# A change to a kernel

A Trainium2 kernel in raw Bass. Each change is traced through the code before it is run; then its result is given, and at the end why.

## The inputs

From the reference program:

~~~python
kernel_name = 'mk_vit_tower_cls_d1_tok_img1024_r4_4e689e'
~~~

The reference program's inputs, by name, type and shape:

~~~text
x: float32 [128, 3, 168, 168]
cls_tok: float32 [1, 1, 256]
L0_tok_pixel_masks: float32 [4, 1, 168, 168]
L0_tok_conv_w: float32 [256, 3, 14, 14]
L0_tok_class_emb: float32 [256]
L0_tok_la_ln_q_g: float32 [256]
L0_tok_la_ln_q_b: float32 [256]
L0_tok_la_wq: float32 [256, 256]
L0_tok_la_ln_kv_g: float32 [256]
L0_tok_la_ln_kv_b: float32 [256]
L0_tok_la_wkv: float32 [256, 512]
L0_tok_la_proj_w: float32 [256, 256]
L0_tok_la_proj_b: float32 [256]
L0_tok_ga_ln_q_g: float32 [256]
L0_tok_ga_ln_q_b: float32 [256]
L0_tok_ga_wq: float32 [256, 256]
L0_tok_ga_ln_kv_g: float32 [256]
L0_tok_ga_ln_kv_b: float32 [256]
L0_tok_ga_wkv: float32 [256, 512]
L0_tok_ga_proj_w: float32 [256, 256]
L0_tok_ga_proj_b: float32 [256]
L0_tok_mod_w: float32 [256, 256]
L0_tok_mod_b: float32 [256]
L0_ffn_w_router: float32 [256, 16]
L0_ffn_w_fc: float32 [16, 256, 128]
L0_ffn_w_gate: float32 [16, 256, 128]
L0_ffn_w_proj: float32 [16, 128, 256]
~~~

## The kernel

This version passes the check below. Parts that the changes do not touch are left out, as marked.

~~~python
from contextlib import ExitStack
import concourse.bass as bass
from concourse import mybir
F32 = mybir.dt.float32
I32 = mybir.dt.int32
F32R = mybir.dt.float32r
ALU = mybir.AluOpType
ACT = mybir.ActivationFunctionType
AX_X = mybir.AxisListType.X
P = 128
EPS = 1e-5
IMGS, CH, IMG, PS, CS = 128, 3, 168, 14, 3
C = 256
HEADS, DH = 8, 32
SIDE = IMG // PS // CS
WIN = SIDE * SIDE
KEYS = CS * CS
PIX = CH * PS * PS
KFULL = PIX // P
KREST = PIX - KFULL * P
KPAD = -(-KREST // 16) * 16
GI = 8
NG = IMGS // GI
GW = GI * WIN
GT = GW * KEYS
BLKS = ((0, 44 * KEYS), (44 * KEYS, 42 * KEYS), (86 * KEYS, 42 * KEYS))
NB = len(BLKS)
NPR = 3 * (KFULL + 1)
CONV_C, CONV_D = 40, 21
TW = P // KEYS
TT = TW * KEYS
NTT = -(-GW // TW)
W0 = [min(TW * t, GW - TW) for t in range(NTT)]
TH = NTT * HEADS
QUADS = [range(i, min(i + 4, NTT)) for i in range(0, NTT, 4)]
SCALE = C ** -0.5
TOK = WIN + 2
TI = 7
R = TI * TOK
NT = -(-IMGS // TI)
LASTR = (IMGS - (NT - 1) * TI) * TOK
E, CAP, H = 16, 2, 128
TS = TI * CAP
SLOTS = NT * TS
ES = E * TS
EH = ES // 2
NEG = 1e30
COLS = ("la_ln_q_g", "la_ln_q_b", "la_ln_kv_g", "la_ln_kv_b", "la_proj_b",
        "ga_ln_q_g", "ga_ln_q_b", "ga_ln_kv_g", "ga_ln_kv_b", "class_emb")
def tower(nc, a, out):
    with ExitStack() as ctx:
        stack = ctx
        def sb(name, shape, dt=F32):
            return stack.enter_context(nc.sbuf_tensor(name, shape, dt))
        def sem(name):
            return ctx.enter_context(nc.semaphore(name))
        scratch = nc.dram_tensor("tower_rows", [IMGS * TOK, C], F32, kind="Internal").ap()
        scratch_img = scratch.rearrange("(b t) c -> b t c", t=TOK)
        ident = sb("ident", [P, P])
        mean_ones = sb("mean_ones", [P, P])
# ... lines 61 to 69 left out
        router = sb("router", [P, 2, E])
        col_vectors = sb("col_vectors", [P, len(COLS), 2])
        cols = {n: col_vectors[:, i, :] for i, n in enumerate(COLS)}
        KEPT_ROWS = ("mod_b", "class_emb", "ga_proj_b")
# ... lines 74 to 116 left out
        with ExitStack() as stack:
# ... lines 118 to 123 left out
            SETUP_ROWS = ("la_ln_kv_g", "ga_ln_kv_g")
# ... lines 125 to 137 left out
        h_rows = sb("h_rows", [P, NT, C])
        n_rows = sb("n_rows", [P, NT, C])
        logit = sb("logit", [P, NT, E])
        hot = sb("hot", [P, 2, NT, E])
        gt1 = sb("gt1", [P, NT, E])
        gt2 = sb("gt2", [P, NT, E])
        gt3 = sb("gt3", [P, NT, E])
        take = sb("take", [P, NT * E, CAP])
        give = sb("give", [P, NT * E, CAP])
        gcol = sb("gcol", [P, NT])
        stat6 = sb("stat6", [P, NT, 6])
        row_mv = sb("row_mv", [P, NT, 2])
        row_var = sb("row_var", [P, NT])
        s_slots = sb("s_slots", [P, 4, R])
        soft2 = sb("soft2", [P, 4, 3])
        nt_t = sb("nt_t", [P, 2, 2, R])
        disp = sb("disp", [P, 2, E, TI, CAP])
        comb = sb("comb", [P, 2, E, TI, CAP])
        comb_t = sb("comb_t", [P, 2, 2, R])
        o_rows = sb("o_rows", [P, 2, 2, C])
        hid = sb("hid", [P, 2, 2, SLOTS])
        y_rows = sb("y_rows", [P, 2, C])
        ps = ctx.enter_context(nc.psum_tensor("ps", [P, 8, 512], F32))
# ... lines 161 to 178 left out
        cls_exp, cls_moved, cls_gathered = sem("cls_exp"), sem("cls_moved"), sem("cls_gathered")
        ffn_in, pad_zero = sem("ffn_in"), sem("pad_zero")
        h_in = [sem(f"h_in_{i}") for i in range(3)]
        lot_known = sem("lot_known")
        rows_normal = sem("rows_normal")
        rows_turned, rows_moved = sem("rows_turned"), sem("rows_moved")
        sums_done, sums_masked, max_found = sem("sums_done"), sem("sums_masked"), sem("max_found")
        exped, inverted, weighted = sem("exped"), sem("inverted"), sem("weighted")
        mixed, added = sem("mixed"), sem("added")
        logits_done, logits_moved = sem("logits_done"), sem("logits_moved")
        p2v = sem("p2v")
        gate_exp, ranked = sem("gate_exp"), sem("ranked")
        disp_made, disp_done, disp_moved = sem("disp_made"), sem("disp_done"), sem("disp_moved")
# ... lines 192 to 197 left out
        def mpn(ap):
            return ap.rearrange("(m p) n -> p m n", p=P)
        LASTW = GW - W0[-2]
        CTX_FILLS = ((0, 0), (0, 1), (0, 2), (1, 0), (1, 1))
        NR = 11
        PF, PM, PT = 5, 5, 4
        AF, AM, AT = 5, 1, 4
        RED_HAT = 1 + 5 + NR + 1
        DF = RED_HAT + 2
        QUAD0 = 4 * 2 + 1
        SCORED = NTT + 2 * len(QUADS) + 5 + NR + 1
        SUBTRACTED = SCORED + 2
        SOFTMAXED = SUBTRACTED + 3
        SPREAD = SOFTMAXED + 2
        DM = SPREAD
        LOCAL, PATCHED = 1, 7
        DT = 8
        W_SPLIT = 4
        SQ_DONE = 4 + 2 * 5 + 2 + 2 + 3
        QHAT_DONE = SQ_DONE + 1 + NR + 3
        GQ_DONE = QHAT_DONE + HEADS
        SETUP_V = GQ_DONE + 2
        CLASS_V = SETUP_V + NR
        MASKS = 8 + 8 + 2 + E
        W_DMAS = 2 + 8 + len(KEPT_ROWS) + len(SETUP_ROWS) + 1
        LOTS = (range(0, 4), range(4, 11), range(11, NT))
        LN2_DONE = 2 * NT + len(LOTS) * (1 + NR) + 2 * NT + 1 + NR
        GATE_MAX = LN2_DONE + 2
        HOT_DONE = GATE_MAX + 4 + 5 + 1 + 5
        def cls_ctx_move(move, k, *args):
            move(ctxv[:, k // 2, :, 64 * (k % 2):64 * (k % 2) + 64].rearrange("p h (g b) -> p g h b", b=GI),
                 ps[:, 1 + k, :].rearrange("p (g h b) -> p g h b", g=NG // 2, h=HEADS), *args).then_inc(cls_moved, 1)
# ... lines 230 to 232 left out
        def _(sp):
            def load(g, j):
                c, n = BLKS[j]
                if not isinstance(g, int) or g >= 1:
                    sp.wait_ge(lo_made, g * NB - NB + j + 1)
                src = a["x"][g] if isinstance(g, int) else a["x"][bass.ds(g, 1)].rearrange("o k t -> (o k) t")
                sp.dma_start(x_raw[:, 0:KFULL, c:c + n],
                             src[0:KFULL * P, c:c + n].rearrange("(k p) t -> p k t", p=P)).then_inc(raw_in[j], 16)
                sp.dma_start(x_raw[0:KPAD, KFULL, c:c + n], src[KFULL * P:KFULL * P + KPAD, c:c + n])\
                    .then_inc(raw_in[j], 16)
            def store(g):
                sp.wait_ge(dve_tail, g * DT + PATCHED)
                sp.dma_start(scratch_img[bass.ds(g * GI, GI), 1:1 + WIN, :], patch[:, :]).then_inc(patch_out, 16)
            for j in range(NB):
                load(0, j)
            sp.dma_start(scratch_img[:, 0:1, :], a["cls_tok"].broadcast_to([IMGS, 1, C])).then_inc(patch_out, 16)
            for g in (1, 2, 3):
                for j in range(NB):
                    load(g, j)
            with sp.Fori(1, NG - 3) as g:
                store(g - 1)
                for j in range(NB):
                    load(g + 3, j)
            for g in range(NG - 3, NG + 1):
                store(g - 1)
                if g == NG - 1:
                    sp.wait_ge(conv_done, NG * 2 * NB)
                    sp.dma_start(w_gate[:, :, :, :], a["w_gate"].rearrange("e (m p) h -> p e m h", p=P))\
                        .then_inc(ffn_in, 16)
                    sp.dma_start(w_fc[:, :, :, :], a["w_fc"].rearrange("e (m p) h -> p e m h", p=P))\
                        .then_inc(ffn_in, 16)
                    sp.dma_start(w_proj[:, :, :], a["w_proj"].rearrange("e h c -> h e c")).then_inc(ffn_in, 16)
            sp.wait_ge(pre_v, CLASS_V + 9)
            sp.wait_ge(patch_out, 16 + 16 * NG)
            sp.dma_start(scratch_img[:, 1 + WIN, :], patch[:, :]).then_inc(cls_out, 16)
            sp.wait_ge(cls_out, 16)
            sp.wait_ge(pad_zero, 1)
            for i, lot in enumerate(LOTS):
                for t in lot:
                    n = R if t < NT - 1 else LASTR
                    sp.dma_start(h_rows[0:n, t, :], scratch[t * R:t * R + n, :]).then_inc(h_in[i], 16)
            for t in range(NT):
                sp.wait_ge(y_made, t + 1)
                n = R if t < NT - 1 else LASTR
                sp.dma_start(out[t * R:t * R + n, :], y_rows[0:n, t % 2, :]).then_inc(out_sem[t % 2], 16)
            sp.wait_ge(out_sem[0], 16 * ((NT + 1) // 2))
            sp.wait_ge(out_sem[1], 16 * (NT // 2))
        @block.gpsimd
        def _(pool):
            pool.memset(ident[:, :], 0.0).then_inc(masks_made, 1)
            pool.memset(mean_ones[:, :], 1.0 / C).then_inc(masks_made, 1)
            for m in (own_window, own_image, own_seq, same_seq):
                pool.memset(m[:, :], 1.0).then_inc(masks_made, 1)
            pool.memset(gq_block[:, :, :], 0.0).then_inc(masks_made, 1)
            n = 7
            pool.wait_ge(masks_made, n)
            pool.affine_select(out=ident[:, :], in_=ident[:, :], compare_op=ALU.not_equal, fill=1.0, base=0,
                               pattern=[[-1, P]], channel_multiplier=1).then_inc(masks_made, 1)
            n += 1
            for m, size, pat in ((own_window, KEYS, [[-KEYS, TW]]), (own_image, WIN, [[-WIN, GI]]),
                                 (own_seq, TOK, [[-TOK, TI]]), (same_seq, TOK, [[-TOK, TI], [0, TOK]])):
                up = [[-s, k] for s, k in pat]
                pool.affine_select(out=m[:, :], in_=m[:, :], compare_op=ALU.is_ge, fill=0.0, base=0,
                                   pattern=pat, channel_multiplier=1).then_inc(masks_made, 1)
                n += 1
                pool.wait_ge(masks_made, n)
                pool.affine_select(out=m[:, :], in_=m[:, :], compare_op=ALU.is_ge, fill=0.0, base=size - 1,
                                   pattern=up, channel_multiplier=-1).then_inc(masks_made, 1)
                n += 1
                pool.wait_ge(masks_made, n)
            pool.affine_select(out=earlier[:, :], in_=same_seq[:, :], compare_op=ALU.is_ge, fill=0.0, base=-1,
                               pattern=[[1, R]], channel_multiplier=-1).then_inc(masks_made, 1)
            pool.tensor_scalar(neg_mask[:, :], same_seq[:, :], -1.0, NEG, ALU.add, ALU.mult).then_inc(masks_made, 1)
            for e in range(E):
                pool.memset(rank_w[:, e:e + 1], float(E - e)).then_inc(masks_made, 1)
            n += 2 + E
            assert n == MASKS
            def split_lo(g, j):
                c, n = BLKS[j]
                pool.wait_ge(hi_made, g * NB + j + 1)
                pool.tensor_tensor(x_lo[:, 0:KFULL, c:c + n], x_raw[:, 0:KFULL, c:c + n],
                                   x_hi[:, 0:KFULL, c:c + n].bitcast(F32), ALU.subtract)
                pool.tensor_tensor(x_lo[0:KREST, KFULL, c:c + n], x_raw[0:KREST, KFULL, c:c + n],
                                   x_hi[0:KREST, KFULL, c:c + n].bitcast(F32), ALU.subtract).then_inc(lo_made, 1)
            for j in range(NB):
                split_lo(0, j)
            with pool.Fori(1, NG) as g:
                for j in range(NB):
                    split_lo(g, j)
            pool.wait_ge(pre_v, CLASS_V + 9)
            pool.memset(h_rows[:, NT - 1, :], 0.0).then_inc(pad_zero, 1)
            for i, lot in enumerate(LOTS):
                pool.wait_ge(lot_known, i + 1)
                for t in lot:
                    pool.tensor_scalar(n_rows[0:R, t, :], h_rows[0:R, t, :], row_mv[0:R, t, 0:1], gcol[0:R, t:t + 1],
                                       ALU.subtract, ALU.mult).then_inc(rows_normal, 1)
        @block.scalar
        def _(act):
            act.dma_start(w_conv[:, 0:KFULL, :], a["conv_w"][0:KFULL * P, :].rearrange("(k p) c -> p k c", p=P))\
# ... lines 332 to 341 left out
            def split_hi(g, j):
                c, n = BLKS[j]
                act.wait_ge(raw_in[j], g * 32 + 32)
                if not isinstance(g, int) or g >= 1:
                    act.wait_ge(conv_done, g * 2 * NB - 2 * NB + 2 * j + 2)
                act.activation(x_hi[:, 0:KFULL, c:c + n], x_raw[:, 0:KFULL, c:c + n], ACT.Copy)
                act.activation(x_hi[0:KREST, KFULL, c:c + n], x_raw[0:KREST, KFULL, c:c + n], ACT.Copy)\
                    .then_inc(hi_made, 1)
            def conv_move(g, slot, n):
                c, w = BLKS[n // 2]
                act.wait_ge(conv_done, g * 2 * NB + n + 1)
                act.activation(pe_t[:, slot, n % 2, c:c + w], ps[:, n % 2, 0:w], ACT.Copy).then_inc(conv_moved, 1)
            def front(g):
                act.wait_ge(pe_front, g * PF + 2)
                for m in range(2):
                    act.activation(red_hat_t[:, m, :], ps[:, 3, P * m:P * m + P], ACT.Identity,
                                   bias=cols["la_ln_q_b"][:, m:m + 1], scale=cols["la_ln_q_g"][:, m:m + 1])\
                        .then_inc(act_front, 1)
                act.wait_ge(pe_front, g * PF + 3)
                act.activation(q_t[:, :, :], ps[:, 2, 0:C], ACT.Copy).then_inc(act_front, 1)
            def front_keys(g):
                for i, j in enumerate((0, 2)):
                    act.wait_ge(pe_front, g * PF + 4 + i)
                    act.activation(qk[:, :, j:HEADS:4, :],
                                   ps[:, j, :].rearrange("p (m h w) -> p m h w", m=2, h=2), ACT.Copy)\
                        .then_inc(act_front, 1)
            def tail_a(g):
                act.wait_ge(pe_tail, g * PT + 2)
                for m in range(2):
                    act.activation(lo_part[:, m, :], ps[:, 7, P * m:P * m + P], ACT.Identity,
                                   bias=cols["la_proj_b"][:, m:m + 1]).then_inc(act_tail, 1)
            def tail_b(g):
                act.wait_ge(pe_tail, g * PT + 3)
                act.activation(lo_all[:, bass.ds(g, 1), :], ps[:, 6, C:2 * C], ACT.Copy).then_inc(group_kept, 1)
# ... lines 376 to 443 left out
            for m in range(2):
                act.activation(agg_t[:, m, :], ps[:, 5, P * m:P * m + P], ACT.Identity,
                               bias=gv_bias[:, m:m + 1]).then_inc(cls_gathered, 1)
            def rows_move(i, t):
                act.wait_ge(rows_turned, i * NT + t + 1)
                act.activation(nt_t[:, t % 2, :, :], ps[:, t % 2, 0:2 * R], ACT.Copy).then_inc(rows_moved, 1)
            rows_move(0, 0)
            rows_move(0, 1)
            for i in range(NT + 1):
                if i + 2 < NT:
                    rows_move(0, i + 2)
                if i < NT:
                    act.wait_ge(max_found, i + 1)
                    act.activation(s_slots[0:R, i % 4, :], s_slots[0:R, i % 4, :], ACT.Exp,
                                   bias=soft2[0:R, i % 4, 0:1], accum_out=soft2[0:R, i % 4, 1:2]).then_inc(exped, 1)
                if i >= 1:
                    t = i - 1
                    act.wait_ge(inverted, t + 1)
                    act.activation(s_slots[0:R, t % 4, :], s_slots[0:R, t % 4, :], ACT.Copy,
                                   scale=soft2[0:R, t % 4, 2:3]).then_inc(weighted, 1)
            for t in range(NT):
                rows_move(1, t)
            act.wait_ge(logits_done, NT)
            act.activation(logit[0:R, :, :], ps[0:R, 2, 0:NT * E], ACT.Copy).then_inc(logits_moved, 1)
            act.wait_ge(p2v, GATE_MAX)
            act.activation(gt1[0:R, :, :], gt1[0:R, :, :], ACT.Exp).then_inc(gate_exp, 1)
            for t in range(NT):
                act.wait_ge(disp_done, t + 1)
                for m in range(2):
                    act.activation(xb[:, m, t, :, :], ps[:, t % 2, ES * m:ES * m + ES], ACT.Copy)\
                        .then_inc(disp_moved, 1)
            def silu(e):
                act.wait_ge(up_done, e + 1)
                if e >= 2:
                    act.wait_ge(hid_done, e - 1)
                act.activation(hid[:, e % 2, 0, :], ps[:, 2 * (e % 2), 0:SLOTS], ACT.Silu).then_inc(silu_done, 1)
# ... lines 480 to 488 left out
            for t in range(NT):
                act.wait_ge(outs_turned, t + 1)
                if t >= 2:
                    act.wait_ge(y_done, t - 1)
                act.activation(o_rows[0:EH, t % 2, :, :], ps[0:EH, t % 2, :], ACT.Copy).then_inc(outs_moved, 1)
        @block.tensor
        def _(pe):
# ... lines 496 to 510 left out
                    for m in range(2):
                        last = pe.matmul(ps[:, 4, 2 * i + hc:2 * i + hc + 1], w[:, m, C + P * hc:C + P * hc + P],
                                         cols[bc][:, m:m + 1], start=(m == 0), stop=(m == 1))
            last.then_inc(pre, 1)
            for m in range(2):
                last = pe.matmul(ps[:, 5, 0:1], mean_ones[:, :], cols["class_emb"][:, m:m + 1],
                                 start=(m == 0), stop=(m == 1))
            last.then_inc(pre, 1)
            pe.wait_ge(pre_v, SQ_DONE)
            for m in range(2):
                last = pe.matmul(ps[:, 5, 1:2], mean_ones[:, :], small[:, 4 + m:5 + m], start=(m == 0), stop=(m == 1))
# ... lines 522 to 553 left out
            def turn_window_sums(g, slot):
                pe.wait_ge(red_made, g * 2 * NB + 2 * NB)
                if not isinstance(g, int) or g >= 1:
                    pe.wait_ge(tok_moved, g * (NTT // 2))
                for m in range(2):
                    last = pe.transpose(ps[:, 2, P * m:P * m + P], red_sum[:, slot, m, :], ident[:, :])
                last.then_inc(pe_front, 1)
            def turn_red_hat(g):
                pe.wait_ge(dve_front, g * DF + RED_HAT)
                for m in range(2):
                    last = pe.transpose(ps[:, 3, P * m:P * m + P], red_hat[:, P * m:P * m + P], ident[:, :])
                last.then_inc(pe_front, 1)
            def queries(g):
                pe.wait_ge(act_front, g * AF + 2)
                for hc in range(2):
                    for m in range(2):
                        last = pe.matmul(ps[:, 2, P * hc:P * hc + P], wq[:, m, P * hc:P * hc + P], red_hat_t[:, m, :],
                                         start=(m == 0), stop=(m == 1))
                last.then_inc(pe_front, 1)
# ... lines 573 to 596 left out
            def project(g):
                pe.wait_ge(act_tail, g * AT + 2)
                for m in range(2):
                    for hc in range(2):
                        last = pe.matmul(ps[:, 7, P * m:P * m + P], proj[:, hc, P * m:P * m + P], agg_t[:, hc, :],
                                         start=(hc == 0), stop=(hc == 1))
                last.then_inc(pe_tail, 1)
            def local_out(g):
                pe.wait_ge(dve_tail, g * DT + LOCAL)
                for m in range(2):
                    last = pe.transpose(ps[:, 6, C + P * m:C + P * m + P], lo_t[:, m, :], ident[:, :])
                last.then_inc(pe_tail, 1)
                for m in range(2):
                    pe.matmul(ps[:, 7, 0:C], lo_t[:, m, :], mod_w[:, m, :], start=(m == 0), stop=(m == 1))
                for m in range(2):
                    last = pe.matmul(ps[:, 7, C:C + HEADS], lo_t[:, m, :], gqk[:, m, :], start=(m == 0), stop=(m == 1))
                last.then_inc(pe_tail, 1)
            def body(g, slot, tail=True, nxt=True):
                at = 0
                def conv(n):
                    nonlocal at
                    if nxt:
                        conv_part(g + 1, at, n)
                        at += n
# ... lines 621 to 656 left out
                def weigh(dst, m, t, windows):
                    return pe.matmul(dst, tok[0:TT, t, P * m:P * m + P],
                                     spread[0:TT, HEADS * t:HEADS * t + HEADS, 0:windows], start=True, stop=True)
# ... lines 660 to 703 left out
            pe.wait_ge(pre_v, CLASS_V + 6)
            pe.transpose(ps[:, 0, P:2 * P], s_mat[:, 0:P], ident[:, :]).then_inc(pre, 1)
            pe.wait_ge(pre_v, CLASS_V + 8)
            pe.wait_ge(group_kept, NG)
# ... lines 708 to 725 left out
            for hc in range(2):
                last = pe.matmul(ps[:, 6, 0:C], agg_t[:, hc, :], gproj[:, hc, :], start=(hc == 0), stop=(hc == 1))
            last.then_inc(pre, 1)
            def turn_rows(i, t):
                pe.wait_ge(rows_normal, i * NT + t + 1)
                if i or t >= 2:
                    pe.wait_ge(rows_moved, i * NT + t - 1)
                for m in range(2):
                    last = pe.transpose(ps[:, t % 2, R * m:R * m + R], n_rows[0:R, t, P * m:P * m + P],
                                        ident[0:R, 0:R])
                last.then_inc(rows_turned, 1)
            def products(t):
                pe.wait_ge(rows_moved, t + 1)
                if t >= 2:
                    pe.wait_ge(sums_masked, t - 1)
                for m in range(2):
                    last = pe.matmul(ps[0:R, 2 + t % 2, 0:R], nt_t[:, t % 2, m, :], nt_t[:, t % 2, m, :],
                                     start=(m == 0), stop=(m == 1))
                last.then_inc(sums_done, 1)
            turn_rows(0, 0)
            turn_rows(0, 1)
            products(0)
            for i in range(NT + 1):
                if i + 2 < NT:
                    turn_rows(0, i + 2)
                if i + 1 < NT:
                    products(i + 1)
                if i >= 1:
                    t = i - 1
                    pe.wait_ge(weighted, t + 1)
                    if t >= 2:
                        pe.wait_ge(added, t - 1)
                    pe.matmul(ps[0:R, 4 + t % 2, 0:C], s_slots[0:R, t % 4, :], n_rows[0:R, t, :],
                              start=True, stop=True).then_inc(mixed, 1)
            turn_rows(1, 0)
            for t in range(NT):
                if t + 1 < NT:
                    turn_rows(1, t + 1)
                pe.wait_ge(rows_moved, NT + t + 1)
                for m in range(2):
                    last = pe.matmul(ps[0:R, 2, E * t:E * t + E], nt_t[:, t % 2, m, :], router[:, m, :],
                                     start=(m == 0), stop=(m == 1))
                last.then_inc(logits_done, 1)
            pe.wait_ge(p2v, HOT_DONE)
            pe.matmul(ps[0:R, 4, 0:NT * E], earlier[0:R, :], hot[0:R, 0, :, :], start=True, stop=True)
            pe.matmul(ps[0:R, 5, 0:NT * E], same_seq[0:R, :], hot[0:R, 0, :, :], start=True, stop=False)
            pe.matmul(ps[0:R, 5, 0:NT * E], earlier[0:R, :], hot[0:R, 1, :, :], start=False, stop=True)\
                .then_inc(ranked, 1)
            for t in range(NT):
                pe.wait_ge(disp_made, t + 1)
                if t >= 2:
                    pe.wait_ge(disp_moved, 2 * t - 2)
                for m in range(2):
# ... lines 779 to 832 left out
        def _(dve):
            def rsqrt(step, settled, v, y, n):
                p = v.shape[0]
                a, b = newton[0:p, 0, 0:n], newton[0:p, 1, 0:n]
                step(dve.tensor_scalar(a.bitcast(I32), v.bitcast(I32), 1, None, ALU.logical_shift_right))
                settled()
                step(dve.tensor_scalar(y.bitcast(I32), a.bitcast(I32), -1.0, float(0x5f3759df), ALU.mult, ALU.add))
                for _ in range(3):
                    settled()
                    step(dve.tensor_tensor(a, y, y, ALU.mult))
                    settled()
                    step(dve.scalar_tensor_tensor(out=b, in0=a, scalar=-0.5, in1=v, op0=ALU.mult, op1=ALU.mult))
                    settled()
                    step(dve.scalar_tensor_tensor(out=y, in0=b, scalar=1.5, in1=y, op0=ALU.add, op1=ALU.mult))
            made = 0
            def first(ins):
                nonlocal made
                made += 1
                ins.then_inc(pre_v, 1)
            def first_settled():
                dve.wait_ge(pre_v, made)
# ... lines 854 to 858 left out
            for kk, k0, k1 in ((P, 0, KFULL), (KREST, KFULL, KFULL + 1)):
                dve.tensor_tensor(w_lo[0:kk, k0:k1, :], w_conv[0:kk, k0:k1, :], w_hi[0:kk, k0:k1, :].bitcast(F32),
                                  ALU.subtract).then_inc(w_split, 1)
            for w, f, gn in ((wkv, wv_fold, "la_ln_kv_g"), (gwkv, gwv_fold, "ga_ln_kv_g")):
                for m in range(2):
# ... lines 864 to 880 left out
            dve.wait_ge(pre, 5)
            first(dve.tensor_copy(v_bias[:, :], ps[:, 4, 0:2]))
            first(dve.tensor_copy(gv_bias[:, :], ps[:, 4, 2:4]))
            dve.wait_ge(pre, 6)
            dve.wait_ge(pre_v, made)
            first(dve.tensor_copy(small[:, 0:1], ps[:, 5, 0:1]))
            dve.wait_ge(pre_v, made)
# ... lines 888 to 913 left out
            def variance(step, settled, st, eps, dst, v):
                step(dve.tensor_scalar(v[:, 1:2], st[:, 1:2], st[:, 4:5], None, ALU.subtract))
                step(dve.tensor_scalar(v[:, 2:3], st[:, 2:3], st[:, 5:6], 4.0 / C, ALU.add, ALU.mult))
                settled()
                step(dve.scalar_tensor_tensor(out=v[:, 3:4], in0=v[:, 1:2], scalar=v[:, 1:2], in1=v[:, 2:3],
                                              op0=ALU.mult, op1=ALU.add))
                settled()
                step(dve.tensor_scalar(dst, v[:, 3:4], 0.25, eps, ALU.mult, ALU.add))
            def window_sums(g, slot, n):
                c, w = BLKS[n // 2]
                dve.wait_ge(conv_moved, g * 2 * NB + n + 1)
                dve.tensor_reduce(red_sum[:, slot, n % 2, c // KEYS:(c + w) // KEYS],
                                  pe_t[:, slot, n % 2, c:c + w].rearrange("p (w k) -> p w k", k=KEYS), AX_X, ALU.add)\
                    .then_inc(red_made, 1)
            def front(g, between=None):
                n = 0
                def step(ins):
                    nonlocal n
                    n += 1
                    ins.then_inc(dve_front, 1)
                def settled():
                    dve.wait_ge(dve_front, g * DF + n)
# ... lines 936 to 953 left out
            def tail_step(ins):
                nonlocal tail_n
                tail_n += 1
                ins.then_inc(dve_tail, 1)
            def tail_local(g, slot):
                nonlocal tail_n
                tail_n = 0
                dve.wait_ge(act_tail, g * AT + 4)
                tail_step(dve.scalar_tensor_tensor(out=lo_t[:, :, :], in0=red_sum[:, slot, :, :], scalar=1.0 / KEYS,
                                                   in1=lo_part[:, :, :], op0=ALU.mult, op1=ALU.add))
# ... lines 964 to 977 left out
                def step(ins):
                    nonlocal n
                    n += 1
                    ins.then_inc(dve_main, 1)
                def settled():
                    dve.wait_ge(dve_main, g * DM + n)
                def sums(i):
                    if nxt:
                        window_sums(g + 1, 1 - slot, i)
                made_at = {}
                def mask(q):
                    dve.wait_ge(pe_main, g * PM + 1 + q)
                    a = HEADS * len(QUADS[q])
                    step(dve.tensor_tensor(masked[0:TT, q % 2, 0:a, :],
                                           ps[0:TT, 4 + q % 2, 0:a * TW].rearrange("p (a w) -> p a w", w=TW),
                                           own_window[0:TT, :].unsqueeze(1).broadcast_to([TT, a, TW]), ALU.mult))
                    made_at[q] = n
                def reduce(q):
                    dve.wait_ge(dve_main, g * DM + made_at[q])
                    a = HEADS * len(QUADS[q])
                    step(dve.tensor_reduce(score[0:TT, 4 * q:4 * q + len(QUADS[q]), :], masked[0:TT, q % 2, 0:a, :],
                                           AX_X, ALU.add))
# ... lines 1000 to 1110 left out
            def step(ins):
                nonlocal n2
                n2 += 1
                ins.then_inc(p2v, 1)
            def settled():
                dve.wait_ge(p2v, n2)
            def row_stats(t):
                step(dve.bn_stats(stat6[0:R, t, :], h_rows[0:R, t, :]))
                dve.wait_ge(p2v, n2)
                step(dve.bn_aggr(row_mv[0:R, t, :], stat6[0:R, t, :]))
            def row_rstd(tiles):
                lo, hi = tiles[0], tiles[-1] + 1
                settled()
                step(dve.tensor_scalar(row_var[0:R, lo:hi], row_mv[0:R, lo:hi, 1], EPS, None, ALU.add))
                settled()
                rsqrt(step, settled, row_var[0:R, lo:hi], gcol[0:R, lo:hi], hi - lo)
            def lot_stats(i):
                dve.wait_ge(h_in[i], 16 * len(LOTS[i]))
                for t in LOTS[i]:
                    step(dve.bn_stats(stat6[0:R, t, :], h_rows[0:R, t, :]))
                settled()
                for t in LOTS[i]:
                    step(dve.bn_aggr(row_mv[0:R, t, :], stat6[0:R, t, :]))
                row_rstd(LOTS[i])
                settled()
                dve.sem_inc(lot_known, 1)
            dve.wait_ge(pad_zero, 1)
            lot_stats(0)
            lot_stats(1)
            for i in range(NT + 2):
                if i == 4:
                    lot_stats(2)
                if i < NT:
                    dve.wait_ge(sums_done, i + 1)
                    if i >= 4:
                        dve.wait_ge(mixed, i - 3)
                    dve.tensor_tensor(s_slots[0:R, i % 4, :], ps[0:R, 2 + i % 2, 0:R], neg_mask[0:R, :], ALU.add)\
                        .then_inc(sums_masked, 1)
                if 1 <= i <= NT:
                    t = i - 1
                    dve.wait_ge(exped, t + 1)
                    dve.reciprocal(soft2[0:R, t % 4, 2:3], soft2[0:R, t % 4, 1:2]).then_inc(inverted, 1)
                if i < NT:
                    dve.wait_ge(sums_masked, i + 1)
                    dve.tensor_reduce(soft2[0:R, i % 4, 0:1], s_slots[0:R, i % 4, :], AX_X, ALU.max, negate=True)\
                        .then_inc(max_found, 1)
                if i >= 2:
                    t = i - 2
                    dve.wait_ge(mixed, t + 1)
                    dve.tensor_tensor(h_rows[0:R, t, :], h_rows[0:R, t, :], ps[0:R, 4 + t % 2, 0:C], ALU.add)\
                        .then_inc(added, 1)
                    dve.wait_ge(added, t + 1)
                    row_stats(t)
            row_rstd(range(NT))
            settled()
            for t in range(NT):
                dve.tensor_scalar(n_rows[0:R, t, :], h_rows[0:R, t, :], row_mv[0:R, t, 0:1], gcol[0:R, t:t + 1],
                                  ALU.subtract, ALU.mult).then_inc(rows_normal, 1)
            assert n2 == LN2_DONE, n2
            dve.wait_ge(logits_moved, 1)
            lg = logit[0:R, :, :]
            def wide(col):
                return col.unsqueeze(2).broadcast_to([R, NT, E])
            step(dve.tensor_reduce(gcol[0:R, :], lg, AX_X, ALU.max))
            settled()
            step(dve.tensor_tensor(gt1[0:R, :, :], lg, wide(gcol[0:R, :]), ALU.subtract))
            assert n2 == GATE_MAX
            dve.wait_ge(gate_exp, 1)
            step(dve.tensor_reduce(gcol[0:R, :], gt1[0:R, :, :], AX_X, ALU.add))
            settled()
            step(dve.reciprocal(gcol[0:R, :], gcol[0:R, :]))
            settled()
            step(dve.tensor_tensor(lg, gt1[0:R, :, :], wide(gcol[0:R, :]), ALU.mult))
            settled()
            step(dve.tensor_copy(gt1[0:R, :, :], lg))
            settled()
            rw = rank_w[0:R, :].unsqueeze(1).broadcast_to([R, NT, E])
            for k in range(2):
                step(dve.tensor_reduce(gcol[0:R, :], gt1[0:R, :, :], AX_X, ALU.max))
                settled()
                step(dve.tensor_tensor(gt2[0:R, :, :], gt1[0:R, :, :], wide(gcol[0:R, :]), ALU.is_equal))
                settled()
                step(dve.tensor_tensor(gt2[0:R, :, :], gt2[0:R, :, :], rw, ALU.mult))
                settled()
                step(dve.tensor_reduce(gcol[0:R, :], gt2[0:R, :, :], AX_X, ALU.max))
                settled()
                step(dve.tensor_tensor(hot[0:R, k, :, :], gt2[0:R, :, :], wide(gcol[0:R, :]), ALU.is_equal))
                settled()
                if k == 0:
                    step(dve.scalar_tensor_tensor(out=gt1[0:R, :, :], in0=hot[0:R, 0, :, :], scalar=-2.0,
                                                  in1=gt1[0:R, :, :], op0=ALU.mult, op1=ALU.add))
                    settled()
            assert n2 == HOT_DONE, (n2, HOT_DONE)
            dve.wait_ge(ranked, 1)
# ... lines 1205 to 1217 left out
            def per_slot(dst, src, t, made_sem):
                dve.tensor_tensor(dst[0:R, t % 2, :, :, :],
                                  src[0:R, E * t:E * t + E, :].unsqueeze(2).broadcast_to([R, E, TI, CAP]),
                                  by_seq, ALU.mult).then_inc(made_sem, 1)
# ... lines 1222 to 1239 left out
            def comb_move(t):
                b = t % 2
                dve.wait_ge(outs_turned, t + 1)
                if t >= 2:
                    dve.wait_ge(y_done, t - 1)
                dve.tensor_copy(comb_t[0:EH, b, :, :],
                                ps[0:EH, 2 + b, 0:C].rearrange("p (k r) -> p k r", k=2)[:, :, 0:R])\
                    .then_inc(comb_moved, 1)
# ... lines 1248 to 1262 left out
def kernel(**inputs):
# ... lines 1264 to 1282 left out
    aps = {n: nc.dram_tensor("in_" + n, x.shape, F32, kind="ExternalInput").ap() for n, x in arrays.items()}
    out = nc.dram_tensor("out_rows", (IMGS * TOK, C), F32, kind="ExternalOutput").ap()
# ... lines 1285 to 1288 left out
~~~

## The check

Each version is built for the chip and then run in the instruction-level simulator with its race detector on. The run must end, and the outputs must be finite and agree with the reference within bounds. A version can fail by a data race, a semaphore race, a deadlock, NaN or inf, wrong values, a read of memory that it has not written, or a refusal by the build. The simulator fills memory that was never written with NaN and refuses most reads of bytes that still belong to an earlier tile.

## Change 1, to the kernel above

~~~diff
--- before.py
+++ after.py
@@ -144,13 +144,16 @@
         gt3 = sb("gt3", [P, NT, E])
         take = sb("take", [P, NT * E, CAP])
         give = sb("give", [P, NT * E, CAP])
-        gcol = sb("gcol", [P, NT])
+        gate_col = sb("gate_col", [P, NT])
         stat6 = sb("stat6", [P, NT, 6])
         row_mv = sb("row_mv", [P, NT, 2])
         row_var = sb("row_var", [P, NT])
+        row_rstd = sb("row_rstd", [P, NT])
+        row_shift = sb("row_shift", [P, NT])
         s_slots = sb("s_slots", [P, 4, R])
         soft2 = sb("soft2", [P, 4, 3])
-        nt_t = sb("nt_t", [P, 2, 2, R])
+        nt_t = sb("nt_t", [P, 3, 2, R])
+        h_t = sb("h_t", [P, 3, 2, R])
         disp = sb("disp", [P, 2, E, TI, CAP])
         comb = sb("comb", [P, 2, E, TI, CAP])
         comb_t = sb("comb_t", [P, 2, 2, R])
@@ -179,13 +182,13 @@
         cls_exp, cls_moved, cls_gathered = sem("cls_exp"), sem("cls_moved"), sem("cls_gathered")
         ffn_in, pad_zero = sem("ffn_in"), sem("pad_zero")
         h_in = [sem(f"h_in_{i}") for i in range(3)]
-        lot_known = sem("lot_known")
-        rows_normal = sem("rows_normal")
+        rows_normal = [sem("even_rows_normal"), sem("odd_rows_normal")]
+        h_turned, h_turned_moved = sem("h_turned"), sem("h_turned_moved")
         rows_turned, rows_moved = sem("rows_turned"), sem("rows_moved")
         sums_done, sums_masked, max_found = sem("sums_done"), sem("sums_masked"), sem("max_found")
         exped, inverted, weighted = sem("exped"), sem("inverted"), sem("weighted")
         mixed, added = sem("mixed"), sem("added")
-        logits_done, logits_moved = sem("logits_done"), sem("logits_moved")
+        logits_done = sem("logits_done")
         p2v = sem("p2v")
         gate_exp, ranked = sem("gate_exp"), sem("ranked")
         disp_made, disp_done, disp_moved = sem("disp_made"), sem("disp_done"), sem("disp_moved")
@@ -213,7 +216,7 @@
         LOCAL, PATCHED = 1, 7
         DT = 8
         W_SPLIT = 4
-        SQ_DONE = 4 + 2 * 5 + 2 + 2 + 3
+        SQ_DONE = 4 + 2 * 5 + 2 + 3 + 3
         QHAT_DONE = SQ_DONE + 1 + NR + 3
         GQ_DONE = QHAT_DONE + HEADS
         SETUP_V = GQ_DONE + 2
@@ -221,9 +224,16 @@
         MASKS = 8 + 8 + 2 + E
         W_DMAS = 2 + 8 + len(KEPT_ROWS) + len(SETUP_ROWS) + 1
         LOTS = (range(0, 4), range(4, 11), range(11, NT))
-        LN2_DONE = 2 * NT + len(LOTS) * (1 + NR) + 2 * NT + 1 + NR
-        GATE_MAX = LN2_DONE + 2
-        HOT_DONE = GATE_MAX + 4 + 5 + 1 + 5
+        LATE = 4
+        LOT_KNOWN = [sum(2 * len(lot) + 2 + NR for lot in LOTS[:i + 1]) for i in range(len(LOTS))]
+        LOT_KNOWN[-1] += 2 * (LATE - 3)
+        LN2_DONE = 2 * NT + len(LOTS) * (2 + NR) + 2 * NT + 2 + NR
+        GATE_MAX = LN2_DONE + 3
+        HOT_DONE = GATE_MAX + 3 + 5 + 1 + 5
+        def lot_of(t):
+            return next(i for i, lot in enumerate(LOTS) if t in lot)
+        def normals(ln, t):
+            return ln * len(range(t % 2, NT, 2)) + t // 2 + 1
         def cls_ctx_move(move, k, *args):
             move(ctxv[:, k // 2, :, 64 * (k % 2):64 * (k % 2) + 64].rearrange("p h (g b) -> p g h b", b=GI),
                  ps[:, 1 + k, :].rearrange("p (g h b) -> p g h b", g=NG // 2, h=HEADS), *args).then_inc(cls_moved, 1)
@@ -321,11 +331,14 @@
                     split_lo(g, j)
             pool.wait_ge(pre_v, CLASS_V + 9)
             pool.memset(h_rows[:, NT - 1, :], 0.0).then_inc(pad_zero, 1)
-            for i, lot in enumerate(LOTS):
-                pool.wait_ge(lot_known, i + 1)
-                for t in lot:
-                    pool.tensor_scalar(n_rows[0:R, t, :], h_rows[0:R, t, :], row_mv[0:R, t, 0:1], gcol[0:R, t:t + 1],
-                                       ALU.subtract, ALU.mult).then_inc(rows_normal, 1)
+            for t in range(0, NT, 2):
+                pool.wait_ge(p2v, LOT_KNOWN[lot_of(t)])
+                pool.tensor_scalar(n_rows[0:R, t, :], h_rows[0:R, t, :], row_mv[0:R, t, 0:1], row_rstd[0:R, t:t + 1],
+                                   ALU.subtract, ALU.mult).then_inc(rows_normal[0], 1)
+            pool.wait_ge(p2v, LN2_DONE)
+            for t in range(0, NT, 2):
+                pool.tensor_scalar(n_rows[0:R, t, :], h_rows[0:R, t, :], row_mv[0:R, t, 0:1], row_rstd[0:R, t:t + 1],
+                                   ALU.subtract, ALU.mult).then_inc(rows_normal[0], 1)
         @block.scalar
         def _(act):
             act.dma_start(w_conv[:, 0:KFULL, :], a["conv_w"][0:KFULL * P, :].rearrange("(k p) c -> p k c", p=P))\
@@ -444,29 +457,40 @@
             for m in range(2):
                 act.activation(agg_t[:, m, :], ps[:, 5, P * m:P * m + P], ACT.Identity,
                                bias=gv_bias[:, m:m + 1]).then_inc(cls_gathered, 1)
-            def rows_move(i, t):
-                act.wait_ge(rows_turned, i * NT + t + 1)
-                act.activation(nt_t[:, t % 2, :, :], ps[:, t % 2, 0:2 * R], ACT.Copy).then_inc(rows_moved, 1)
-            rows_move(0, 0)
-            rows_move(0, 1)
-            for i in range(NT + 1):
-                if i + 2 < NT:
-                    rows_move(0, i + 2)
+            def rows_move(t):
+                act.wait_ge(rows_turned, t + 1)
+                act.activation(nt_t[:, t % 3, :, :], ps[:, t % 2, 0:2 * R], ACT.Copy).then_inc(rows_moved, 1)
+            def normal(t):
+                act.activation(n_rows[0:R, t, :], h_rows[0:R, t, :], ACT.Identity, bias=row_shift[0:R, t:t + 1],
+                               scale=row_rstd[0:R, t:t + 1]).then_inc(rows_normal[1], 1)
+            for t in (1, 3):
+                act.wait_ge(p2v, LOT_KNOWN[lot_of(t)])
+                normal(t)
+            for t in range(3):
+                rows_move(t)
+            for i in range(NT + 5):
+                if i % 2 == 0 and i + 5 < NT:
+                    act.wait_ge(p2v, LOT_KNOWN[lot_of(i + 5)])
+                    normal(i + 5)
+                if i + 3 < NT:
+                    rows_move(i + 3)
+                if 5 <= i:
+                    t = i - 5
+                    act.wait_ge(h_turned, t + 1)
+                    act.activation(h_t[:, t % 3, :, :], ps[:, 6, 0:2 * R], ACT.Copy).then_inc(h_turned_moved, 1)
+                if 1 <= i <= NT:
+                    t = i - 1
+                    act.wait_ge(inverted, t + 1)
+                    act.activation(s_slots[0:R, t % 4, :], s_slots[0:R, t % 4, :], ACT.Copy,
+                                   scale=soft2[0:R, t % 4, 2:3]).then_inc(weighted, 1)
                 if i < NT:
                     act.wait_ge(max_found, i + 1)
                     act.activation(s_slots[0:R, i % 4, :], s_slots[0:R, i % 4, :], ACT.Exp,
                                    bias=soft2[0:R, i % 4, 0:1], accum_out=soft2[0:R, i % 4, 1:2]).then_inc(exped, 1)
-                if i >= 1:
-                    t = i - 1
-                    act.wait_ge(inverted, t + 1)
-                    act.activation(s_slots[0:R, t % 4, :], s_slots[0:R, t % 4, :], ACT.Copy,
-                                   scale=soft2[0:R, t % 4, 2:3]).then_inc(weighted, 1)
-            for t in range(NT):
-                rows_move(1, t)
-            act.wait_ge(logits_done, NT)
-            act.activation(logit[0:R, :, :], ps[0:R, 2, 0:NT * E], ACT.Copy).then_inc(logits_moved, 1)
             act.wait_ge(p2v, GATE_MAX)
             act.activation(gt1[0:R, :, :], gt1[0:R, :, :], ACT.Exp).then_inc(gate_exp, 1)
+            for t in range(1, NT, 2):
+                normal(t)
             for t in range(NT):
                 act.wait_ge(disp_done, t + 1)
                 for m in range(2):
@@ -511,6 +535,8 @@
                     for m in range(2):
                         last = pe.matmul(ps[:, 4, 2 * i + hc:2 * i + hc + 1], w[:, m, C + P * hc:C + P * hc + P],
                                          cols[bc][:, m:m + 1], start=(m == 0), stop=(m == 1))
+            for m in range(2):
+                last = pe.matmul(ps[:, 4, E:2 * E], mean_ones[:, :], router[:, m, :], start=(m == 0), stop=(m == 1))
             last.then_inc(pre, 1)
             for m in range(2):
                 last = pe.matmul(ps[:, 5, 0:1], mean_ones[:, :], cols["class_emb"][:, m:m + 1],
@@ -726,10 +752,10 @@
             for hc in range(2):
                 last = pe.matmul(ps[:, 6, 0:C], agg_t[:, hc, :], gproj[:, hc, :], start=(hc == 0), stop=(hc == 1))
             last.then_inc(pre, 1)
-            def turn_rows(i, t):
-                pe.wait_ge(rows_normal, i * NT + t + 1)
-                if i or t >= 2:
-                    pe.wait_ge(rows_moved, i * NT + t - 1)
+            def turn_rows(t):
+                pe.wait_ge(rows_normal[t % 2], normals(0, t))
+                if t >= 2:
+                    pe.wait_ge(rows_moved, t - 1)
                 for m in range(2):
                     last = pe.transpose(ps[:, t % 2, R * m:R * m + R], n_rows[0:R, t, P * m:P * m + P],
                                         ident[0:R, 0:R])
@@ -739,39 +765,47 @@
                 if t >= 2:
                     pe.wait_ge(sums_masked, t - 1)
                 for m in range(2):
-                    last = pe.matmul(ps[0:R, 2 + t % 2, 0:R], nt_t[:, t % 2, m, :], nt_t[:, t % 2, m, :],
+                    last = pe.matmul(ps[0:R, 2 + t % 2, 0:R], nt_t[:, t % 3, m, :], nt_t[:, t % 3, m, :],
                                      start=(m == 0), stop=(m == 1))
                 last.then_inc(sums_done, 1)
-            turn_rows(0, 0)
-            turn_rows(0, 1)
-            products(0)
-            for i in range(NT + 1):
-                if i + 2 < NT:
-                    turn_rows(0, i + 2)
-                if i + 1 < NT:
-                    products(i + 1)
-                if i >= 1:
-                    t = i - 1
-                    pe.wait_ge(weighted, t + 1)
-                    if t >= 2:
-                        pe.wait_ge(added, t - 1)
-                    pe.matmul(ps[0:R, 4 + t % 2, 0:C], s_slots[0:R, t % 4, :], n_rows[0:R, t, :],
-                              start=True, stop=True).then_inc(mixed, 1)
-            turn_rows(1, 0)
-            for t in range(NT):
-                if t + 1 < NT:
-                    turn_rows(1, t + 1)
-                pe.wait_ge(rows_moved, NT + t + 1)
-                for m in range(2):
-                    last = pe.matmul(ps[0:R, 2, E * t:E * t + E], nt_t[:, t % 2, m, :], router[:, m, :],
+            def mix(t):
+                pe.wait_ge(weighted, t + 1)
+                if t >= 2:
+                    pe.wait_ge(added, t - 1)
+                pe.matmul(ps[0:R, 4 + t % 2, 0:C], s_slots[0:R, t % 4, :], n_rows[0:R, t, :],
+                          start=True, stop=True).then_inc(mixed, 1)
+            def turn_h(t):
+                pe.wait_ge(added, t + 1)
+                if t >= 1:
+                    pe.wait_ge(h_turned_moved, t)
+                for m in range(2):
+                    last = pe.transpose(ps[:, 6, R * m:R * m + R], h_rows[0:R, t, P * m:P * m + P], ident[0:R, 0:R])
+                last.then_inc(h_turned, 1)
+            def route(t):
+                pe.wait_ge(h_turned_moved, t + 1)
+                for m in range(2):
+                    last = pe.matmul(ps[0:R, 7, E * t:E * t + E], h_t[:, t % 3, m, :], router[:, m, :],
                                      start=(m == 0), stop=(m == 1))
                 last.then_inc(logits_done, 1)
+            for t in range(3):
+                turn_rows(t)
+            for t in range(2):
+                products(t)
+            for i in range(NT + 6):
+                if i + 3 < NT:
+                    turn_rows(i + 3)
+                if i + 2 < NT:
+                    products(i + 2)
+                for stage, ago in ((mix, 2), (turn_h, 4), (route, 6)):
+                    if 0 <= i - ago < NT:
+                        stage(i - ago)
             pe.wait_ge(p2v, HOT_DONE)
             pe.matmul(ps[0:R, 4, 0:NT * E], earlier[0:R, :], hot[0:R, 0, :, :], start=True, stop=True)
             pe.matmul(ps[0:R, 5, 0:NT * E], same_seq[0:R, :], hot[0:R, 0, :, :], start=True, stop=False)
             pe.matmul(ps[0:R, 5, 0:NT * E], earlier[0:R, :], hot[0:R, 1, :, :], start=False, stop=True)\
                 .then_inc(ranked, 1)
             for t in range(NT):
+                pe.wait_ge(rows_normal[t % 2], normals(1, t))
                 pe.wait_ge(disp_made, t + 1)
                 if t >= 2:
                     pe.wait_ge(disp_moved, 2 * t - 2)
@@ -881,6 +915,8 @@
             dve.wait_ge(pre, 5)
             first(dve.tensor_copy(v_bias[:, :], ps[:, 4, 0:2]))
             first(dve.tensor_copy(gv_bias[:, :], ps[:, 4, 2:4]))
+            first(dve.tensor_tensor(router[:, :, :], router[:, :, :],
+                                    ps[:, 4, E:2 * E].unsqueeze(1).broadcast_to([P, 2, E]), ALU.subtract))
             dve.wait_ge(pre, 6)
             dve.wait_ge(pre_v, made)
             first(dve.tensor_copy(small[:, 0:1], ps[:, 5, 0:1]))
@@ -1118,12 +1154,15 @@
                 step(dve.bn_stats(stat6[0:R, t, :], h_rows[0:R, t, :]))
                 dve.wait_ge(p2v, n2)
                 step(dve.bn_aggr(row_mv[0:R, t, :], stat6[0:R, t, :]))
-            def row_rstd(tiles):
+            def find_rstd(tiles):
                 lo, hi = tiles[0], tiles[-1] + 1
                 settled()
                 step(dve.tensor_scalar(row_var[0:R, lo:hi], row_mv[0:R, lo:hi, 1], EPS, None, ALU.add))
                 settled()
-                rsqrt(step, settled, row_var[0:R, lo:hi], gcol[0:R, lo:hi], hi - lo)
+                rsqrt(step, settled, row_var[0:R, lo:hi], row_rstd[0:R, lo:hi], hi - lo)
+                settled()
+                step(dve.scalar_tensor_tensor(out=row_shift[0:R, lo:hi], in0=row_mv[0:R, lo:hi, 0], scalar=-1.0,
+                                              in1=row_rstd[0:R, lo:hi], op0=ALU.mult, op1=ALU.mult))
             def lot_stats(i):
                 dve.wait_ge(h_in[i], 16 * len(LOTS[i]))
                 for t in LOTS[i]:
@@ -1131,14 +1170,13 @@
                 settled()
                 for t in LOTS[i]:
                     step(dve.bn_aggr(row_mv[0:R, t, :], stat6[0:R, t, :]))
-                row_rstd(LOTS[i])
-                settled()
-                dve.sem_inc(lot_known, 1)
+                find_rstd(LOTS[i])
+                assert n2 == LOT_KNOWN[i]
             dve.wait_ge(pad_zero, 1)
             lot_stats(0)
             lot_stats(1)
-            for i in range(NT + 2):
-                if i == 4:
+            for i in range(NT + 3):
+                if i == LATE:
                     lot_stats(2)
                 if i < NT:
                     dve.wait_ge(sums_done, i + 1)
@@ -1154,51 +1192,50 @@
                     dve.wait_ge(sums_masked, i + 1)
                     dve.tensor_reduce(soft2[0:R, i % 4, 0:1], s_slots[0:R, i % 4, :], AX_X, ALU.max, negate=True)\
                         .then_inc(max_found, 1)
-                if i >= 2:
-                    t = i - 2
+                if i >= 3:
+                    t = i - 3
                     dve.wait_ge(mixed, t + 1)
                     dve.tensor_tensor(h_rows[0:R, t, :], h_rows[0:R, t, :], ps[0:R, 4 + t % 2, 0:C], ALU.add)\
                         .then_inc(added, 1)
                     dve.wait_ge(added, t + 1)
                     row_stats(t)
-            row_rstd(range(NT))
-            settled()
-            for t in range(NT):
-                dve.tensor_scalar(n_rows[0:R, t, :], h_rows[0:R, t, :], row_mv[0:R, t, 0:1], gcol[0:R, t:t + 1],
-                                  ALU.subtract, ALU.mult).then_inc(rows_normal, 1)
+            find_rstd(range(NT))
             assert n2 == LN2_DONE, n2
-            dve.wait_ge(logits_moved, 1)
             lg = logit[0:R, :, :]
             def wide(col):
                 return col.unsqueeze(2).broadcast_to([R, NT, E])
-            step(dve.tensor_reduce(gcol[0:R, :], lg, AX_X, ALU.max))
+            dve.wait_ge(logits_done, NT)
             settled()
-            step(dve.tensor_tensor(gt1[0:R, :, :], lg, wide(gcol[0:R, :]), ALU.subtract))
+            step(dve.tensor_tensor(lg, ps[0:R, 7, 0:NT * E].rearrange("p (t e) -> p t e", t=NT),
+                                   wide(row_rstd[0:R, :]), ALU.mult))
+            settled()
+            step(dve.tensor_reduce(gate_col[0:R, :], lg, AX_X, ALU.max))
+            settled()
+            step(dve.tensor_tensor(gt1[0:R, :, :], lg, wide(gate_col[0:R, :]), ALU.subtract))
             assert n2 == GATE_MAX
             dve.wait_ge(gate_exp, 1)
-            step(dve.tensor_reduce(gcol[0:R, :], gt1[0:R, :, :], AX_X, ALU.add))
+            step(dve.tensor_reduce(gate_col[0:R, :], gt1[0:R, :, :], AX_X, ALU.add))
             settled()
-            step(dve.reciprocal(gcol[0:R, :], gcol[0:R, :]))
+            step(dve.reciprocal(gate_col[0:R, :], gate_col[0:R, :]))
             settled()
-            step(dve.tensor_tensor(lg, gt1[0:R, :, :], wide(gcol[0:R, :]), ALU.mult))
-            settled()
-            step(dve.tensor_copy(gt1[0:R, :, :], lg))
+            step(dve.tensor_tensor(lg, gt1[0:R, :, :], wide(gate_col[0:R, :]), ALU.mult))
             settled()
             rw = rank_w[0:R, :].unsqueeze(1).broadcast_to([R, NT, E])
             for k in range(2):
-                step(dve.tensor_reduce(gcol[0:R, :], gt1[0:R, :, :], AX_X, ALU.max))
-                settled()
-                step(dve.tensor_tensor(gt2[0:R, :, :], gt1[0:R, :, :], wide(gcol[0:R, :]), ALU.is_equal))
+                left = lg if k == 0 else gt1[0:R, :, :]
+                step(dve.tensor_reduce(gate_col[0:R, :], left, AX_X, ALU.max))
+                settled()
+                step(dve.tensor_tensor(gt2[0:R, :, :], left, wide(gate_col[0:R, :]), ALU.is_equal))
                 settled()
                 step(dve.tensor_tensor(gt2[0:R, :, :], gt2[0:R, :, :], rw, ALU.mult))
                 settled()
-                step(dve.tensor_reduce(gcol[0:R, :], gt2[0:R, :, :], AX_X, ALU.max))
-                settled()
-                step(dve.tensor_tensor(hot[0:R, k, :, :], gt2[0:R, :, :], wide(gcol[0:R, :]), ALU.is_equal))
+                step(dve.tensor_reduce(gate_col[0:R, :], gt2[0:R, :, :], AX_X, ALU.max))
+                settled()
+                step(dve.tensor_tensor(hot[0:R, k, :, :], gt2[0:R, :, :], wide(gate_col[0:R, :]), ALU.is_equal))
                 settled()
                 if k == 0:
                     step(dve.scalar_tensor_tensor(out=gt1[0:R, :, :], in0=hot[0:R, 0, :, :], scalar=-2.0,
-                                                  in1=gt1[0:R, :, :], op0=ALU.mult, op1=ALU.add))
+                                                  in1=lg, op0=ALU.mult, op1=ALU.add))
                     settled()
             assert n2 == HOT_DONE, (n2, HOT_DONE)
             dve.wait_ge(ranked, 1)
~~~

### Trace

1. The diff, hunk by hunk.
 - Buffers: `gcol` becomes `gate_col`. `row_rstd` and `row_shift` are new, `nt_t` grows to 3 slots, and `h_t` (3 slots) is new.
 - Semaphores: `rows_normal` becomes a pair, `h_turned` and `h_turned_moved` are added, `lot_known` and `logits_moved` go.
 - Constants: `SQ_DONE` +1; `LATE`, `LOT_KNOWN`, `LN2_DONE`, `GATE_MAX`, `HOT_DONE`.
 - Pool: normalises even tiles, twice.
 - ACT: normalises odd tiles, moves `h_t` out of bank 6, order in loop changed.
 - PE setup: router mean into bank 4, columns 16 to 31.
 - PE loop: depth 3; `turn_h` in bank 6, `route` in bank 7.
 - DVE: subtracts the router mean; computes `row_shift`; adds the residual one trip later; reads logits from bank 7; drops the `gt1` copy.

2. Sizes: WIN=16, TOK=18, R=126, NT=19, E=16. `nt_t` grows 1008 bytes, `h_t` takes 3024, the two columns 152: about 4.1 KiB per partition. The total cannot be formed because allocations are left out. Bank 6 holds 252 floats and bank 7 holds 304, both under 512.

3. Do the counts agree? `find_rstd` is 1+11+1=13 steps. Lot 0: 4+4+13=21, `LOT_KNOWN[0]`=21. Lot 1: 14+13 gives 48. Lot 2 runs at i=4, after `row_stats(0)` at i=3 added 2: 48+2+16+13=79, and the constant is 77+2=79. `LN2_DONE`=38+39+38+13=128; the code gives 77+38+13=128. The gate adds 3, then 3+5+1+5, as the new lines do. The one extra `first(...)` matches `SQ_DONE`'s extra 1, which the later setup constants inherit.

4. Is the router algebra right? `mean_ones` is 1/C, so the two matmuls give the mean of each router column over 256 channels. h·(router − mean) equals (h − mean h)·router, and the multiply by `row_rstd` completes the normalisation. The operands are legal: one PSUM input to `tensor_tensor`, router in SBUF. DVE writes router only after `pre` reaches 5, whose increment now sits on the router matmul. PE's wait for the router load is in left-out lines; `mean_ones` is read by the very next matmul too, with no wait between. The earlier columns 0 to 3 of bank 4 are finished groups, and `start` clears bits, not data, as the Trainium skill's PSUM page states.

5. Who writes what the normalisers read? Row 21 of `p2v` is the `row_shift` step itself, so `wait_ge(p2v, 21)` covers `row_mv`, `row_rstd` and `row_shift`, and h rows through DVE's `h_in` wait. Odd tiles: ACT does 1 and 3, then at i=0,2,…,12 tiles 5,7,…,17: nine. Pool does 0,2,…,18: ten. `normals(1, 1)`=9+0+1=10, `normals(1, 0)`=10+0+1=11; both are right. Each of the pair has one incrementing engine, so no count mixes Pool and ACT.

6. Can the loops deadlock? Start: turns 0,1,2 need `rows_moved` 1, supplied by ACT's `rows_move(0)`, which follows normals 1 and 3 on lot 0.
 - i=0: PE `turn_rows(3)`, `products(2)` needs `sums_masked` 1 from DVE i=0. ACT `rows_move(3)`, then exp 0 on `max_found` 1.
 - i=2: PE `mix(0)` needs `weighted` 1 from ACT i=1, which needs `inverted` 1 from DVE i=1, which needs exp 0.
 - i=3: DVE waits `mixed` 1, from PE i=2.
 - i=6: ACT `normal(11)` needs `p2v` 79, from DVE i=4, which depends on nothing later than PE trip 3.
 - Middle, PE trip i: `mix(i-2)` needs `weighted` i-1 (ACT trip i-1) and `added` i-3 (DVE trip i-1). `turn_h(i-4)` needs `added` i-3, and `h_turned_moved` i-4 from ACT trip i, which first needs only `turn_rows(i+3)`, issued earlier in PE's trip. `route(i-6)` needs ACT trip i-1.
 - End: `mix(18)` at i=20, DVE's add 18 at i=21, `turn_h(18)` at i=22, ACT's move at i=23, `route(18)` at i=24. The ranges 25, 24 and 22 reach these. No cycle is found.

7. Is `nt_t`'s slot safe? `rows_move(t)` overwrites what `products(t-3)` read and waits only for `rows_turned`. `turn_rows(t)` is issued at i=t-3, after `products(t-2)` at i=t-4; for t=3 after products 0 and 1 before the loop. The Trainium skill's TensorE page says matmuls complete in program order, so the turn's increment covers the read.

8. Same question for `h_t`: the move of t needs `route(t-3)` finished. `route(t-3)` is in trip t+3 and `turn_h(t)` in trip t+4, so `h_turned` covers it. Bank 6 is single, and `turn_h(t)` waits `h_turned_moved` t. Both hold.

9. Other reuse. DVE trip i writes slot i%4 of `s_slots` after `mixed` i-3, i.e. `mix(i-4)`, its last reader. `mix(t)` into bank 4+t%2 waits `added` t-1, DVE's read of t-2. `products(t)` waits `sums_masked` t-1. Banks 6 and 7 held earlier group and class results; `turn_h(0)` follows `added` 1, and that DVE loop follows `pad_zero`, itself after `CLASS_V + 9`. `row_stats(t)` overwrites `row_mv` after `mixed`, which followed the first normal of t; the final `find_rstd` follows every add.

10. Second normalisation: Pool waits `LN2_DONE`, ACT `GATE_MAX`; both imply all mixes have read `n_rows`. The disp loop gained `wait_ge(rows_normal[t % 2], normals(1, t))`, needed now that routing no longer waits on these rows. Nothing ACT needs there depends on disp.

11. Gate: the DVE read of bank 7 waits `logits_done` 19; all 304 columns on 126 partitions are written. `lg` now stands where the copy in `gt1` stood for k=0, and after k=0 `gt1`=hot·(−2)+lg, the same value as before. Each dependent pair has `settled()`, except the subtract and the sum around the exp, which ACT's wait for `GATE_MAX` and DVE's wait for `gate_exp` order. Padding rows stay zero with finite rstd, so no NaN arises.

12. Every suspicion closed. The riskiest new access is ACT's write into `h_t[:, t % 3]` without its own wait on `route(t-3)`, closed by `act.wait_ge(h_turned, t + 1)` together with PE's order. What remains is the unseen SBUF total and setup waits. The forecast is a pass.

Verdict before the run: it passes the check (chance of passing: 88 in 100).

### Result

The version passed the check.

## Why change 1 passed

A near version failed with a data race:

~~~text
RaceCondition: Single-core race (core 0)
WRITE(nt_t) without proper synchronization with prior op READ(nt_t) which is PE instruction #3325, but this WRITE is only synchronized with PE instructions through #3324.
Prior Instruction I-2471 :  PE Matmult wait:S[rows_moved]>=1 out=[dt.float32@ps_set+1024:[[4096, 126], [1, 126]]] in=[dt.float32@nt_t_set:[[504, 128], [1, 126]], dt.float32@nt_t_set:[[504, 128], [1, 126]]] start_tensor_calc=True stop_tensor_calc=False tile_size=(128, 128) tile_position=(0, 0) 
[cut]
~~~

From that version to this one:

~~~diff
--- before.py
+++ after.py
@@ -153,6 +153,6 @@
         s_slots = sb("s_slots", [P, 4, R])
         soft2 = sb("soft2", [P, 4, 3])
-        nt_t = sb("nt_t", [P, 2, 2, R])
-        h_t = sb("h_t", [P, 2, 2, R])
+        nt_t = sb("nt_t", [P, 3, 2, R])
+        h_t = sb("h_t", [P, 3, 2, R])
         disp = sb("disp", [P, 2, E, TI, CAP])
         comb = sb("comb", [P, 2, E, TI, CAP])
@@ -460,5 +460,5 @@
             def rows_move(t):
                 act.wait_ge(rows_turned, t + 1)
-                act.activation(nt_t[:, t % 2, :, :], ps[:, t % 2, 0:2 * R], ACT.Copy).then_inc(rows_moved, 1)
+                act.activation(nt_t[:, t % 3, :, :], ps[:, t % 2, 0:2 * R], ACT.Copy).then_inc(rows_moved, 1)
             def normal(t):
                 act.activation(n_rows[0:R, t, :], h_rows[0:R, t, :], ACT.Identity, bias=row_shift[0:R, t:t + 1],
@@ -478,5 +478,5 @@
                     t = i - 5
                     act.wait_ge(h_turned, t + 1)
-                    act.activation(h_t[:, t % 2, :, :], ps[:, 6, 0:2 * R], ACT.Copy).then_inc(h_turned_moved, 1)
+                    act.activation(h_t[:, t % 3, :, :], ps[:, 6, 0:2 * R], ACT.Copy).then_inc(h_turned_moved, 1)
                 if 1 <= i <= NT:
                     t = i - 1
@@ -766,5 +766,5 @@
                     pe.wait_ge(sums_masked, t - 1)
                 for m in range(2):
-                    last = pe.matmul(ps[0:R, 2 + t % 2, 0:R], nt_t[:, t % 2, m, :], nt_t[:, t % 2, m, :],
+                    last = pe.matmul(ps[0:R, 2 + t % 2, 0:R], nt_t[:, t % 3, m, :], nt_t[:, t % 3, m, :],
                                      start=(m == 0), stop=(m == 1))
                 last.then_inc(sums_done, 1)
@@ -785,5 +785,5 @@
                 pe.wait_ge(h_turned_moved, t + 1)
                 for m in range(2):
-                    last = pe.matmul(ps[0:R, 7, E * t:E * t + E], h_t[:, t % 2, m, :], router[:, m, :],
+                    last = pe.matmul(ps[0:R, 7, E * t:E * t + E], h_t[:, t % 3, m, :], router[:, m, :],
                                      start=(m == 0), stop=(m == 1))
                 last.then_inc(logits_done, 1)
~~~

The easiest place to break is the reuse of transposed-row slots under the deeper prefetch. ACT's `rows_move(t)` writes `nt_t` after only `act.wait_ge(rows_turned, t + 1)`, so the turn it waits for must be issued after the slot's last reader on PE. The Trainium skill's TensorE page says matmuls complete in program order.

PE now issues `turn_rows` 0, 1 and 2 before `products(0)`. With `t % 2`, `rows_move(2)` writes slot 0 while its wait covers only `turn_rows(2)`. The message shows this: the read waits `S[rows_moved]>=1` and writes ps offset 1024, bank 2, so it is the first matmul of `products(0)`, #3325. Coverage ends at #3324, likely the last transpose of `turn_rows(2)`. The writer is not named; likely it is `rows_move(2)`. The old kernel also had two slots, but issued `turn_rows(0, 2)` after `products(0)`.

With `nt_t[:, t % 3, :, :]`, tile 2 takes a fresh slot and tile 3 reuses slot 0 after `products(0)`. The two-slot `h_t` had the same weakness: `turn_h(t)` precedes `route(t-2)` in one trip. That race is derived from the code, not run. With three slots, `route(t-3)` lies one trip earlier.

On a chip. No chip run of this version is shown, and a pass in the simulator leaves that open.

The trace in hindsight. The forecast was right. Steps 7 and 8 decided it: they set each slot's last reader against the turn that ACT waits for, and step 12 names `h_t`, where the near version also lacked an order.

Step 6 has two false details. "turns 0,1,2 need `rows_moved` 1": only `turn_rows(2)` waits on it, through `if t >= 2`. "first needs only `turn_rows(i+3)`": ACT trip i also waits `h_turned` i-4 and, on even trips up to 12, `p2v` for `normal(i + 5)`. Neither changes the absence of a cycle.

The other counts recompute: 21, 48, 79 and 128, with 9 odd and 10 even tiles. The pass settles, for the simulator, the SBUF total and the setup waits in left-out lines, on which steps 2, 4 and part of 9 rested.

To carry over. When a software pipeline is deepened, check for every ring buffer that the event its writer waits for covers the slot's last reader: for a reader on PE, for example, that reader's own increment or that of a matmul or transpose issued after it, in the prologue and within a trip as well as across trips.
